# A change to a kernel

A Trainium2 kernel in Tile. Each change is traced through the code before it is run; then its result is given, and at the end why.

## The inputs

The reference program's inputs, by name, type and shape:

~~~text
x: float32 [625, 1024]
src: int32 [20625]
dst: int32 [20625]
edge_type_8: int32 [20625]
L0_gnn_weight: float32 [8, 1024, 1024]
L0_gnn_root: float32 [1024, 1024]
L0_gnn_bias: float32 [1024]
L0_gnn_w_gate: float32 [2048, 1024]
L0_gnn_b_gate: float32 [1024]
L0_ffn_weight_int8: int8 [1024, 1024]
L0_ffn_weight_scale: float32 [1024, 1]
L0_ffn_bias: float32 [1024]
L1_gnn_W: float32 [1024, 1024]
L1_gnn_b: float32 [1024]
L1_ffn_router_w: float32 [1024, 8]
L1_ffn_w1: float32 [8, 1024, 256]
L1_ffn_b1: float32 [8, 256]
L1_ffn_w2: float32 [8, 256, 1024]
L1_ffn_b2: float32 [8, 1024]
L1_ffn_sw1: float32 [1024, 256]
L1_ffn_sb1: float32 [256]
L1_ffn_sw2: float32 [256, 1024]
L1_ffn_sb2: float32 [1024]
~~~

## The kernel

This version passes the check below. Parts that the changes do not touch are left out, as marked.

~~~python
from contextlib import ExitStack
import concourse.bass as bass
import concourse.tile as tile
from concourse import mybir
from concourse.masks import make_identity
from concourse._compat import with_exitstack
F32 = mybir.dt.float32
BF16 = mybir.dt.bfloat16
F32R = mybir.dt.float32r
I32 = mybir.dt.int32
I8 = mybir.dt.int8
AF = mybir.ActivationFunctionType
ALU = mybir.AluOpType
AX = mybir.AxisListType
PSUM = bass.MemoryType.PSUM
DRAM = bass.MemoryType.DRAM
N = 625
D = 1024
P = 125
P16 = 112
NT = N // P
KD = D // 128
HC = 512
R = 8
E = 20625
ET = E // P
LIMIT = 4095
PAIRS = ((0, 1), (2, 3))
EG = 11
BEFORE = 4096.0
YB = 8
NE = 8
NL = 3
F = 256
CAP = 196
CP = CAP // 2
EPS = 1e-5
MAGIC = 12582912.0
NN = N * N
ZC = 509
COLS = 48 * ZC
# ... lines 42 to 73 left out
):
    nc = tc.nc
    const = ctx.enter_context(tc.tile_pool(name="const", bufs=1))
    keep = ctx.enter_context(tc.tile_pool(name="keep", bufs=1))
    small = ctx.enter_context(tc.tile_pool(name="small", bufs=4))
    dram = ctx.enter_context(tc.tile_pool(name="dram", bufs=1, space=DRAM))
    ps_mm = ctx.enter_context(tc.tile_pool(name="ps_mm", bufs=4, space=PSUM))
    ps_tr = ctx.enter_context(tc.tile_pool(name="ps_tr", bufs=2, space=PSUM))
    ps_sm = ctx.enter_context(tc.tile_pool(name="ps_sm", bufs=2, space=PSUM))
    wts = ctx.enter_context(tc.tile_pool(name="wts", bufs=4))
    def after(d, earlier):
        for e in earlier:
            tc.add_manual_dep(
                d.ins,
                e.ins.name,
                mybir.DependencyInfo(mybir.DependencyClass.Sync, mybir.DependencyReason.DATA),
                reason="memory that indices choose",
            )
    def behind(d, earlier):
        tc.add_manual_dep(
            d.ins,
            earlier.ins.name,
            mybir.DependencyInfo(mybir.DependencyClass.NoSync, mybir.DependencyReason.DATA),
            reason="issue order",
        )
    def mm_tile():
        return ps_mm.tile([128, HC], F32, tag="mm", name="mm")
    queued = []
    def in_order(d):
        if queued:
            behind(d, queued[-1])
        queued.append(d)
        return d
    def spread(queue, o, i):
        return [queue.dma_start(o[a:b], i[a:b]) for a, b in ((0, P16), (P16, P))]
    def row_tile(pool, v, tag, queue=nc.sync):
        t = pool.tile([P, v.shape[0]], F32, tag=tag, name=tag)
        spread(queue, t, bass.AP(tensor=v.tensor, offset=v.offset, ap=[[0, P], [1, v.shape[0]]]))
        return t
    def w_chunk(pool, w, k0, c0, nk=4, cols=HC, chain=False):
        t = pool.tile([128, nk, cols], F32, tag="w", name="w")
        d = nc.sync.dma_start(
            t,
            w[k0 * 128 : (k0 + nk) * 128, c0 : c0 + cols].rearrange("(k p) n -> p k n", p=128),
        )
        if pool is wts or chain:
            in_order(d)
        return t
    def rsqrt(y, v, shape):
        s = small.tile(shape, F32, tag="rq_s", name="rq_s")
        nc.scalar.activation(s, v, AF.Sqrt)
        y0 = small.tile(shape, F32, tag="rq_y", name="rq_y")
        nc.vector.reciprocal(y0, s)
        t = small.tile(shape, F32, tag="rq_t", name="rq_t")
        nc.vector.tensor_mul(t, v, y0)
        nc.vector.tensor_mul(t, t, y0)
        nc.vector.tensor_scalar(t, t, -0.5, 1.5, op0=ALU.mult, op1=ALU.add)
        nc.vector.tensor_mul(y, y0, t)
    def ln_stats(mean_rstd, v):
        st = small.tile([P, 2, 6], F32, tag="ln_st", name="ln_st")
        for c in range(2):
            nc.vector.bn_stats(st[:, c, :], v[:, c * HC : (c + 1) * HC])
        mv = small.tile([P, 2], F32, tag="ln_mv", name="ln_mv")
        nc.vector.bn_aggr(mv, st.rearrange("p a b -> p (a b)"))
        nc.vector.tensor_copy(mean_rstd[:, 0:1], mv[:, 0:1])
        ve = small.tile([P, 1], F32, tag="ln_ve", name="ln_ve")
        nc.vector.tensor_scalar_add(ve, mv[:, 1:2], EPS)
        rsqrt(mean_rstd[:, 1:2], ve, [P, 1])
    def ln_apply(o, v, mean_rstd):
        return nc.vector.tensor_scalar(
            o, v, mean_rstd[:, 0:1], mean_rstd[:, 1:2], op0=ALU.subtract, op1=ALU.mult
        )
    def layernorm(o, v):
        mr = small.tile([P, 2], F32, tag="ln_mr", name="ln_mr")
        ln_stats(mr, v)
        return ln_apply(o, v, mr)
    def transposed(oT, c0, v, n, evacuate=None):
        for g in range(KD // 4):
            ps = ps_tr.tile([128, 4, 128], F32, tag="tr", name="tr")
            for k in range(4):
                f = (4 * g + k) * 128
                last = nc.tensor.transpose(ps[:, k, :n], v[:, f : f + 128], ident[:n, :n])
            o = oT[:, 4 * g : 4 * g + 4, c0 : c0 + n]
            if evacuate is None:
                nc.scalar.copy(o, ps[:, :, :n])
            else:
                evacuate(o, ps[:, :, :n])
        return last
    ident = const.tile([128, 128], F32, name="ident")
    make_identity(nc, ident)
    ones = const.tile([P, P], F32, name="ones")
    nc.vector.memset(ones, 1.0)
    ones_r = const.tile([P, 2], F32R, name="ones_r")
    nc.vector.tensor_copy(ones_r, ones[:, :2])
    tri = const.tile([P, P], F32, name="tri")
    nc.gpsimd.affine_select(
        tri, ones, pattern=[[1, P]], compare_op=ALU.is_gt, fill=0.0, base=0, channel_multiplier=-1
    )
    xT = keep.tile([128, KD, N], F32, name="xT")
    X = [keep.tile([P, D], F32, name=f"X{t}") for t in range(NT)]
    mr0 = [keep.tile([P, 2], F32, name=f"mr{t}") for t in range(NT)]
    rc = keep.tile([P, R, NT], F32, name="rc")
    deg = keep.tile([P, NT], F32, name="deg")
    btot_flat = keep.tile([128, NT * N], F32, name="btot")
    btot = btot_flat[:P, :].rearrange("p (k n) -> p k n", k=NT)
    tokens = dram.tile([N + 2 * CP, D], F32, name="tokens")
    total = dram.tile([N + 2 * CP, D], F32, name="total")
    key_rows = dram.tile([ET, P], F32, name="key_rows")
    convs = ctx.enter_context(ExitStack())
    yp = convs.enter_context(tc.tile_pool(name="yp", bufs=YB))
    units = ctx.enter_context(ExitStack())
    tp = units.enter_context(tc.tile_pool(name="tp", bufs=1))
    rows = units.enter_context(tc.tile_pool(name="rows", bufs=1))
    up = units.enter_context(tc.tile_pool(name="up", bufs=2))
    edges = ctx.enter_context(ExitStack())
    ep = edges.enter_context(tc.tile_pool(name="ep", bufs=1))
    ew = edges.enter_context(tc.tile_pool(name="ew", bufs=2))
    pe_last = None
    posted = []
    group = []
    counting = iter(())
    def on_pe(f, *args, **flags):
        nonlocal pe_last
        if pe_last is None:
            pe_last = f(*args, **flags)
        else:
            with tc.issue_after(pe_last.ins):
                pe_last = f(*args, **flags)
    def load_x(t):
        for d in spread(nc.sync, X[t], x[t * P : (t + 1) * P, :]):
            in_order(d)
    def weight_block(w, i, h):
        return w_chunk(wts, w, 4 * i, h * HC)
    load_x(NT - 1)
    root_w = [[weight_block(root, 0, 0), None], [None, None]]
    load_x(0)
    root_w[1][0] = weight_block(root, 1, 0)
    load_x(1)
    for i in range(2):
        root_w[i][1] = weight_block(root, i, 1)
    for t in range(2, NT - 1):
        load_x(t)
    if not exact:
        raw = ep.tile([P, 3, ET], I32, name="raw")
        for i, v in enumerate((src, dst, etype)):
            spread(nc.scalar, raw[:, i, :], v.rearrange("(p t) -> p t", p=P))
        zero = ep.tile([128, ZC], F32, name="zero")
        nc.vector.memset(zero, 0.0)
        table_rows = table.rearrange("(p c z) o -> p c (z o)", p=128, z=ZC)
        group = []
        def clear_table(c):
            group.append(
                in_order(
                    nc.sync.dma_start(
                        table_rows[:, c : c + 12, :], zero[:, None, :].to_broadcast([128, 12, ZC])
                    )
                )
            )
        clear_table(0)
        clear_table(12)
        fl = ep.tile([P, 3, ET], F32, name="fl")
        key = ep.tile([P, ET], F32, name="key")
        keyT = ep.tile([128, 2, P], F32, name="keyT")
        def make_keys():
            nc.vector.tensor_copy(fl, raw)
            nc.vector.scalar_tensor_tensor(
                key, fl[:, 0, :], float(N), fl[:, 1, :], op0=ALU.mult, op1=ALU.add
            )
            nc.vector.scalar_tensor_tensor(
                key, fl[:, 2, :], float(NN), key, op0=ALU.mult, op1=ALU.add
            )
            ps = ps_tr.tile([128, 4, 128], F32, tag="tr", name="tr")
            for i, n in enumerate((128, ET - 128)):
                nc.tensor.transpose(ps[:n, i, :P], key[:, i * 128 : i * 128 + n], ident[:P, :P])
                nc.vector.tensor_copy(keyT[:n, i, :], ps[:n, i, :P])
                for a, b in ((0, n // 16 * 16), (n // 16 * 16, n)):
                    if a < b:
                        nc.scalar.dma_start(key_rows[i * 128 + a : i * 128 + b, :], keyT[a:b, i, :])
        spare = ep.tile([P, EG], F32, name="spare")
        nc.gpsimd.iota(
            spare,
            pattern=[[P, EG]],
# ... lines 256 to 260 left out
        WM = (2 * EG - 1) * P
        wm = ep.tile([P, WM], F32, name="wm")
        nc.gpsimd.memset(wm, 1.0)
        nc.gpsimd.affine_select(
            wm,
            wm,
# ... lines 267 to 272 left out
        hits = ep.tile([P, ET], F32, name="hits")
        idx = ep.tile([P, ET], I32, name="idx")
        def count_edges():
            nonlocal group
            group_ = group
            last_sent = []
            for g in range(ET // EG):
                kr = ew.tile([P, EG * P], F32, tag="kr", name="kr")
                rows_g = key_rows[g * EG : (g + 1) * EG, :]
                d = nc.gpsimd.dma_start(
                    kr, bass.AP(tensor=rows_g.tensor, offset=rows_g.offset, ap=[[0, P], [1, EG * P]])
                )
                if g >= 3:
                    behind(d, last_sent[g - 3])
                for j in range(EG):
                    c = g * EG + j
                    junk = ep.tile([P, EG * P], F32, tag="junk", name="junk")
                    d = nc.vector.scalar_tensor_tensor(
                        junk,
                        kr,
                        key[:, c : c + 1],
                        wm[:, (EG - 1 - j) * P : (2 * EG - 1 - j) * P],
                        op0=ALU.is_equal,
                        op1=ALU.mult,
                        accum_out=hits[:, c : c + 1],
                    )
                    if posted:
                        behind(d, posted[-1])
                    yield
                s = slice(g * EG, (g + 1) * EG)
                first = ew.tile([P, EG], F32, tag="first", name="first")
                nc.vector.tensor_scalar(first, hits[:, s], BEFORE - 0.5, None, op0=ALU.is_lt)
                dd = ew.tile([P, EG], F32, tag="dd", name="dd")
                nc.vector.tensor_sub(dd, key[:, s], spare)
                nc.vector.tensor_mul(dd, dd, first)
                nc.vector.tensor_add(idx[:, s], dd, spare)
                sent = []
                for j in range(EG):
                    c = g * EG + j
                    d = nc.gpsimd.indirect_dma_start(
                        out=table,
                        out_offset=bass.IndirectOffsetOnAxis(ap=idx[:, c : c + 1], axis=0),
                        in_=hits[:, c : c + 1],
                        in_offset=None,
                        compute_op=ALU.add,
                    )
                    for other in sent:
                        tc.declare_no_dep(d.ins, other.ins, reason="keys of a group differ")
                    after(d, group_)
                    sent.append(d)
                group_ = sent
                last_sent.append(sent[-1])
            group = group_
    rel_b_row = row_tile(rows, rel_b, "row", nc.scalar)
    b_gate_row = row_tile(rows, b_gate, "row2", nc.scalar)
    sums = btot_flat[:, : 3 * len(PAIRS) * 4 * P].rearrange("p (s k n) -> p s k n", k=4, n=P)
    def block(t, i):
        return xT[:, 4 * i : 4 * i + 4, t * P : (t + 1) * P]
    def post(d):
        posted.append(d)
    def combine_rows(p):
        t0, t1 = PAIRS[p]
        s1, s2, s4 = (sums[:, 3 * p + i] for i in range(3))
        nc.vector.tensor_add(s1, block(t1, 0), block(t1, 1))
        nc.vector.tensor_sub(s2, s1, block(t0, 0))
        nc.vector.tensor_sub(block(t1, 0), block(t0, 0), block(t1, 0))
        post(nc.vector.tensor_sub(s4, block(t0, 1), s2))
    def combine_weights(b):
        t1, t2, t4 = (tp.tile([128, 4, HC], F32, tag=f"t{i}", name=f"t{i}") for i in (1, 2, 4))
        for o, v, w in ((t1, b[0][1], b[0][0]), (t2, b[1][1], t1), (t4, b[1][0], t2)):
            d = nc.vector.tensor_sub(o, v, w)
            if posted:
                behind(d, posted[-1])
        return t1, t2, t4
    def quarter(ps, lhs, rhs, start=True, stop=True):
        for k in range(4):
            last = nc.tensor.matmul(
                ps[:P, :], lhs[:, k], rhs[:, k], start=(start and k == 0), stop=(stop and k == 3)
            )
        return last
    paced = 0
    def go_on():
        nonlocal paced
        paced += 1
        for _ in range(2 if paced % 6 == 0 else 1):
            next(counting, None)
    def tile_alone(b, put, h):
        ps = mm_tile()
        for i in range(2):
            on_pe(quarter, ps, block(NT - 1, i), b[i][h], i == 0, i == 1)
            go_on()
        nc.scalar.copy(put(NT - 1, h), ps[:P, :])
    def tile_pair(b, ts, put, p, between=()):
        t0, t1 = PAIRS[p]
        s1, s2, s4 = (sums[:, 3 * p + i] for i in range(3))
        steps = iter(between)
        def product(lhs, rhs):
            ps = mm_tile()
            on_pe(quarter, ps, lhs, rhs)
            for f in next(steps, ()):
                f()
            go_on()
            return ps[:P, :]
        p1, u2, u3 = (up.tile([P, HC], F32, tag=f"u{i}", name=f"u{i}") for i in range(3))
        ps = product(block(t0, 0), b[0][0])
        nc.scalar.copy(p1, ps)
        ps = product(s2, ts[1])
        post(nc.vector.tensor_add(u2, ps, p1))
        ps = product(block(t0, 1), b[1][0])
        post(nc.vector.tensor_add(put(t0, 0), ps, p1))
        ps = product(block(t1, 0), b[0][1])
        post(nc.vector.tensor_add(u3, ps, u2))
        ps = product(s1, ts[0])
        post(nc.vector.tensor_add(put(t1, 1), ps, u3))
        post(nc.vector.tensor_add(u2, ps, u2))
        ps = product(block(t1, 1), ts[2])
        post(nc.vector.tensor_add(put(t1, 0), ps, u3))
        ps = product(s4, b[1][1])
        post(nc.vector.tensor_add(put(t0, 1), ps, u2))
    def last_weight(b):
        nc.vector.tensor_sub(b[0][1], b[1][1], b[0][1])
    def normed_tile(t):
        ln_stats(mr0[t], X[t])
        ln_apply(X[t], X[t], mr0[t])
    def turned_tile(t):
        on_pe(transposed, xT, t * P, X[t], P)
    def put_root(t, h):
        return X[t][:, h * HC : (h + 1) * HC]
    normed_tile(NT - 1)
    turned_tile(NT - 1)
    normed_tile(0)
    if not exact:
        make_keys()
    normed_tile(1)
    tile_alone(root_w, put_root, 0)
    turned_tile(0)
    turned_tile(1)
    combine_rows(0)
    root_t = combine_weights(root_w)
    tile_alone(root_w, put_root, 1)
    last_weight(root_w)
    for t in range(2, NT - 1):
        normed_tile(t)
    tile_pair(
        root_w, root_t, put_root, 0,
        [(), (), (), (), (lambda: turned_tile(2),), (lambda: turned_tile(3), lambda: combine_rows(1))],
    )
    tile_pair(root_w, root_t, put_root, 1)
    for t in range(NT):
        nc.vector.tensor_add(X[t], X[t], rel_b_row)
    ydram = [dram.tile([P, NT, D], F32, name=f"yd{r}") for r in range(R)]
    held = {}
    GATE_X = R
    def unit(r):
        nonlocal counting
        w = rel_w[r] if r < R else w_gate[D:]
        b = [[None, None], [None, None]]
        for h in range(2):
            for i in range(2):
                b[i][h] = weight_block(w, i, h)
                if r == 0 and not exact and i == 1:
                    clear_table(24 + 12 * h)
        if r == 0 and not exact:
            counting = count_edges()
        ys = {}
        def put(t, h):
            if t not in ys:
                ys[t] = yp.tile([P, D], F32, tag="y", name="y")
            return ys[t][:, h * HC : (h + 1) * HC]
        def send(ts):
            for t in ts:
                if r == GATE_X:
                    nc.vector.tensor_add(ys[t], ys[t], b_gate_row)
                if r < R - 1:
                    spread(nc.scalar, ydram[r][:, t, :], ys[t])
                elif r == GATE_X:
                    spread(nc.scalar, gate_x[:, t, :], ys[t])
        ts = combine_weights(b)
        for h in range(2):
            tile_alone(b, put, h)
        last_weight(b)
        send((NT - 1,))
        for p in range(len(PAIRS)):
            tile_pair(b, ts, put, p)
            send(PAIRS[p])
        held[r] = ys
    gate_x = dram.tile([P, NT, D], F32, name="gate_x")
    for r in (*range(R - 1), GATE_X, R - 1):
        unit(r)
    for _ in counting:
        pass
    act_last = nc.scalar.copy(rc[:, 0, :], ident[:P, :NT])
    edges.close()
    units.close()
    counts = table[: R * NN, :].rearrange("(r s d) o -> r s (d o)", r=R, s=N)
    bp = convs.enter_context(tc.tile_pool(name="bp", bufs=2))
    crp = convs.enter_context(tc.tile_pool(name="crp", bufs=1))
    hp = convs.enter_context(tc.tile_pool(name="hp", bufs=7))
    def apply_counts(r, h, a, y, pool):
        hs = slice(h * HC, (h + 1) * HC)
        if h == 0:
            one = (ones_r if a.dtype == F32R else ones)[:, :2]
            crow = pool.tile([1, N], F32, tag="crow", name="crow")
            for c0, c1 in ((0, 376), (375, N)):
                cn = ps_sm.tile([128, HC], F32, tag="sm", name="cn")
                for k in range(NT):
                    nc.tensor.matmul(
                        cn[:2, : c1 - c0], one, a[:, k, c0:c1], start=(k == 0), stop=(k == NT - 1)
                    )
                nc.vector.tensor_scalar_max(crow[:, c0:c1], cn[:1, : c1 - c0], 1.0)
        for t in range(NT):
            ps = mm_tile()
            for k in range(NT):
                lhs = a[:, k, t * P : (t + 1) * P]
                for part in y[k]:
                    last = nc.tensor.matmul(
                        ps[:P, :],
                        lhs,
                        part,
                        start=(k == 0 and part is y[k][0]),
                        stop=(k == NT - 1 and part is y[k][-1]),
                    )
            if h == 0 and t == 0:
                ct = ps_tr.tile([128, 4, 128], F32, tag="tr", name="tr")
                for j in range(NT):
                    nc.tensor.matmul(
                        ct[:P, 0, j : j + 1], crow[:, j * P : (j + 1) * P], ones[:1, :1]
                    )
                nc.vector.reciprocal(rc[:, r, :], ct[:P, 0, :NT])
            added = nc.vector.scalar_tensor_tensor(
                X[t][:, hs],
                ps[:P, :],
                rc[:, r, t : t + 1],
                X[t][:, hs],
                op0=ALU.mult,
                op1=ALU.add,
            )
        return last, added
    counted = {}
    def count_tiles(r):
        return counts[r].rearrange("(k p) d -> p k d", p=P)
    for r in range(R):
        for a, b in ((0, P16), (P16, P)):
            d = nc.gpsimd.dma_start(
                btot[a:b], count_tiles(r)[a:b], **({"accum_op": ALU.add} if r else {})
            )
            after(d, group)
    def load_counts(r):
        counted[r] = bp.tile([P, NT, N], F32 if exact else F32R, tag="b", name="b")
        for d in spread(nc.sync, counted[r].bitcast(F32), count_tiles(r)):
            after(in_order(d), group)
    def load_y(r, ks):
        for k in ks:
            y = yp.tile([P, D], F32, tag="y", name="y")
            for d in spread(nc.sync, y, ydram[r][:, k, :]):
                in_order(d)
            held.setdefault(r, {})[k] = y
    def use_counts(r):
        for h in range(2):
            halves = []
            for k in range(NT):
                y = held[r][k][:, h * HC : (h + 1) * HC]
                if exact:
                    halves.append([y])
                    continue
                hi = hp.tile([P, HC], F32R, tag="hi", name="hi")
                behind(nc.scalar.copy(hi, y), act_last)
                lo = hp.tile([P, HC], F32R, tag="lo", name="lo")
                nc.vector.tensor_sub(lo, y, hi.bitcast(F32))
                halves.append([lo, hi])
            with tc.issue_after(pe_last.ins):
                last, added = apply_counts(r, h, counted[r], halves, crp)
        return last, added
    order = [R - 1, *range(R - 1)]
    load_counts(order[0])
    load_counts(order[1])
    gate_w = [[weight_block(w_gate, i, h) for i in range(2)] for h in range(2)]
    for n, r in enumerate(order):
        if n + 1 < R:
            load_y(order[n + 1], range(YB - NT))
        pe_last, added = use_counts(r)
        if n + 1 < R:
            load_y(order[n + 1], range(YB - NT, NT))
        if n + 2 < R:
            load_counts(order[n + 2])
    convs.close()
    late = ctx.enter_context(tc.tile_pool(name="late", bufs=4))
    work = ctx.enter_context(tc.tile_pool(name="work", bufs=2))
    mp = ctx.enter_context(tc.tile_pool(name="mp", bufs=1))
    tail = ctx.enter_context(ExitStack())
    cp = tail.enter_context(tc.tile_pool(name="cp", bufs=1))
    gated = tail.enter_context(ExitStack())
    gp = gated.enter_context(tc.tile_pool(name="gp", bufs=1))
    def flat_tile(dt=F32):
        return gp.tile([128, NT * D], dt, tag="flat", name="flat")
    flat = flat_tile()
    uT = flat[:, : KD * N].rearrange("p (k n) -> p k n", k=KD)
    th, gx = [], []
    for t in range(NT):
        transposed(uT, t * P, X[t], P)
        th_flat = gp.tile([128, D], F32, name=f"th{t}")
        th.append(th_flat[:P, :])
        nc.scalar.activation(th[t], X[t], AF.Tanh)
        for d in spread(nc.sync, X[t], x[t * P : (t + 1) * P, :]):
            in_order(d)
    for t in range(NT):
        xn = work.tile([P, D], F32, tag="xn", name="xn")
        ln_apply(xn, X[t], mr0[t])
        nc.vector.tensor_sub(th[t], th[t], xn)
        nc.gpsimd.tensor_add(X[t], X[t], xn)
    def gate(t, h):
        hs = slice(h * HC, (h + 1) * HC)
        ps = mm_tile()
        for i in range(2):
            for k in range(4):
                last = nc.tensor.matmul(
                    ps[:P, :],
                    uT[:, 4 * i + k, t * P : (t + 1) * P],
                    gate_w[h][i][:, k, :],
                    start=(i == 0 and k == 0),
                    stop=(i == 1 and k == 3),
                )
        z = work.tile([P, HC], F32, tag="z", name="z")
        nc.vector.tensor_add(z, ps[:P, :], gx[t][:, hs])
        nc.vector.tensor_mul(z, z, th[t][:, hs])
        added = nc.vector.tensor_add(X[t][:, hs], z, X[t][:, hs])
        return last, added
    def raw_chunk():
        return late.tile([128, 4, HC], F32, tag="w", name="w").rearrange("p a b -> p (a b)")
# ... lines 602 to 609 left out
    for k in range(KD):
        nc.gpsimd.tensor_copy(wb[k // 4][:, k % 4, :], w8[:, k, :])
    q_bias_row = row_tile(work, q_bias, "row")
    am = gp.tile([P, NT], F32, name="am")
    dis = cp.tile([P, NT], F32, name="dis")
    for t in range(NT):
        gx_t = work.tile([P, D], F32, tag="gx", name="gx")
        for d in spread(nc.sync, gx_t, gate_x[:, t, :]):
            in_order(d)
        gx.append(gx_t)
        for h in range(2):
            with tc.issue_after(pe_last.ins):
                pe_last, added = gate(t, h)
        if t == 1:
            behind(nc.vector.tensor_reduce(deg, btot, AX.X, ALU.add), added)
            dm = small.tile([P, 1], F32, tag="dm", name="dm")
            nc.vector.tensor_reduce(dm, deg, AX.X, ALU.max)
            deg1 = cp.tile([P, NT], F32, name="deg1")
            nc.vector.tensor_scalar_add(deg1, deg, 1.0)
            rsqrt(dis, deg1, [P, NT])
            for k in range(NT):
                nc.vector.tensor_add(
                    btot[:, k, k * P : (k + 1) * P], btot[:, k, k * P : (k + 1) * P], ident[:P, :P]
                )
        if t == 3 and not exact:
            ps = ps_sm.tile([128, HC], F32, tag="sm", name="dmT")
            with tc.issue_after(pe_last.ins):
                pe_last = nc.tensor.transpose(ps[:P, :P], dm.to_broadcast([P, P]), ident[:P, :P])
            nc.vector.tensor_reduce(dmi, ps[:P, :P], AX.X, ALU.max)
        xq = th[t]
        layernorm(xq, X[t])
        nc.vector.tensor_reduce(am[:, t : t + 1], xq, AX.X, ALU.max, apply_absolute_value=True)
        if t < NT - 1:
            transposed(xT, t * P, xq, P)
            nc.gpsimd.tensor_add(X[t], X[t], q_bias_row)
    aT = cp.tile([P, NT * N], F32 if exact else F32R, tag="aT", name="aT")
    aT = aT.rearrange("p (k n) -> p k n", k=NT)
    with tc.issue_after(pe_last.ins):
        for k in range(NT):
            for j0, j1 in ((0, 4), (4, NT)):
                ps = ps_tr.tile([128, 4, 128], F32, tag="tr", name="tr")
                for j in range(j0, j1):
                    nc.tensor.transpose(
                        ps[:P, j - j0, :P], btot[:, k, j * P : (j + 1) * P], ident[:P, :P]
                    )
                nc.scalar.copy(aT[:, j0:j1, k * P : (k + 1) * P], ps[:P, : j1 - j0, :P])
        transposed(xT, (NT - 1) * P, th[NT - 1], P)
    am1 = small.tile([P, 1], F32, tag="am1", name="am1")
    nc.vector.tensor_reduce(am1, am, AX.X, ALU.max)
    ps = ps_sm.tile([128, HC], F32, tag="sm", name="amT")
    pe_last = nc.tensor.transpose(ps[:, :P], am1.to_broadcast([P, 128]), ident[:P, :P])
    xs_scale = small.tile([128, 1], F32, tag="xs_scale", name="xs_scale")
    nc.vector.tensor_reduce(xs_scale, ps[:, :P], AX.X, ALU.max)
    nc.vector.tensor_scalar(xs_scale, xs_scale, 1.0 / 127.0, EPS, op0=ALU.mult, op1=ALU.max)
    inv = small.tile([128, 1], F32, tag="inv", name="inv")
    nc.vector.reciprocal(inv, xs_scale)
    q_flat = btot_flat.bitcast(BF16)[:, : KD * N]
    qT = q_flat.rearrange("p (k n) -> p k n", k=KD)
    dve_last = []
    def in_turn(d):
        if dve_last:
            behind(d, dve_last[-1])
        dve_last.append(d)
    def quantize(t):
        v = xT[:, :, t * P : (t + 1) * P]
        in_turn(nc.vector.tensor_scalar(v, v, inv, MAGIC, op0=ALU.mult, op1=ALU.add))
        q = qT[:, :, t * P : (t + 1) * P]
        nc.vector.tensor_scalar(q, v, MAGIC - 128.0, MAGIC, op0=ALU.max, op1=ALU.subtract)
        in_turn(nc.vector.tensor_scalar_min(q, q, 127.0))
        if t == NT - 1:
            in_turn(nc.vector.tensor_add(X[t], X[t], q_bias_row))
    q_scale_row = row_tile(work, q_scale, "row")
    gcn_b_row = row_tile(work, gcn_b, "row")
# ... lines 683 to 685 left out
    if not exact:
        los = [late.tile([128, 2 * D], F32R, tag="w", name="w") for _ in range((NT + 1) // 2)]
        for t in range(NT):
            parts[t].append(los[t // 2][:P, t % 2 * D : (t % 2 + 1) * D])
    def quantized(t):
        for h in range(2):
# ... lines 692 to 701 left out
            z = work.tile([P, HC], F32, tag="z", name="z")
# ... lines 703 to 710 left out
    def columns(t):
        transposed(xT, t * P, th[t], P)
        for h in range(2):
# ... lines 714 to 723 left out
            z = work.tile([P, HC], F32, tag="z", name="z")
# ... lines 725 to 739 left out
    def rows_of(t, h, ps, ks):
        for k in ks:
            for part in parts[k]:
                last = nc.tensor.matmul(
                    ps[:P, :],
                    aT[:, k, t * P : (t + 1) * P],
                    part[:, h * HC : (h + 1) * HC],
                    start=(k == 0 and part is parts[k][0]),
                    stop=(k == NT - 1 and part is parts[k][-1]),
                )
        return last
    rw = mp.tile([128, KD, NE], F32, name="rw")
    nc.scalar.dma_start(rw, router_w.rearrange("(k p) e -> p k e", p=128))
    b1_sb = mp.tile([128, NE, 2], F32, name="b1_sb")
    nc.scalar.dma_start(b1_sb, b1)
    sb1_sb = mp.tile([128, 2], F32, name="sb1_sb")
    nc.scalar.dma_start(sb1_sb, sb1)
    zrow = work.tile([P, D], F32, tag="xn", name="xn")[:CP, :]
# ... lines 758 to 762 left out
    def iota(t, pattern, base, channel):
        nc.gpsimd.iota(
            t,
            pattern=pattern,
            base=base,
            channel_multiplier=channel,
            allow_small_or_imprecise_dtypes=True,
        )
        return t
    io8 = iota(mp.tile([P, NT, NE], F32, name="io8"), [[0, NT], [1, NE]], -NE, 0)
    io_cap = iota(mp.tile([P, CAP], F32, name="io_cap"), [[1, CAP]], 0, 0)
    io_tok = iota(mp.tile([P, NT, NE], F32, name="io_tok"), [[P, NT], [0, NE]], 0, 1)
    io_free = iota(mp.tile([CP, 2, NE], F32, name="io_free"), [[CP, 2], [0, NE]], N, 1)
    digits = mp.tile([P, NT, 2], BF16, name="digits")
    iota(digits[:, :, 0], [[1, NT]], 0, 0)
    iota(digits[:, :, 1], [[0, NT]], 0, 1)
    ones_b = mp.tile([P, P], BF16, name="ones_b")
    nc.gpsimd.tensor_copy(ones_b, ones)
    tri_b = mp.tile([P, P], BF16, name="tri_b")
    nc.gpsimd.tensor_copy(tri_b, tri)
    lgT = mp.tile([NE, N], F32, name="lgT")
    ps_lg = ps_sm.tile([128, HC], F32, tag="sm", name="lg")
# ... lines 785 to 806 left out
    def router(t):
        transposed(xT, t * P, th[t], P)
        ts = slice(t * P, (t + 1) * P)
        ps = ps_sm.tile([128, HC], F32, tag="sm", name="lgT")
        for k in range(KD):
            last = nc.tensor.matmul(
                ps[:NE, :P], rw[:, k, :], xT[:, k, ts], start=(k == 0), stop=(k == KD - 1)
            )
        nc.scalar.copy(lgT[:, ts], ps[:NE, :P])
        return last
    hidden = []
    def shared_hidden(fc):
        f, c0, c1 = fc
# ... lines 820 to 834 left out
    def logits(_):
        for t in range(NT):
            last = nc.tensor.transpose(
                ps_lg[:P, t * NE : (t + 1) * NE], lgT[:, t * P : (t + 1) * P], ident[:NE, :NE]
            )
        return last
    def in_steps(steps):
        nonlocal pe_last
        for step, arg in steps:
            with tc.issue_after(pe_last.ins):
                pe_last = step(arg)
# ... lines 846 to 853 left out
    def tile3(name, dt=F32):
        return mp.tile(S3, dt, name=name)
    def tile2(name):
        return mp.tile([P, NT], F32, name=name)
    def wide(v):
        return v[:, :, None].to_broadcast(S3)
# ... lines 860 to 870 left out
    NM = 2 * NE + NL
    both = mp.tile([P, NT, NM], BF16, name="masks")
# ... lines 873 to 875 left out
    def argmax_mask(i, v):
        top = tile2(f"top{i}")
        nc.vector.tensor_reduce(top, v, AX.X, ALU.max)
        eq = tile3(f"eq{i}")
        nc.vector.tensor_tensor(eq, v, wide(top), ALU.is_equal)
        nc.vector.tensor_mul(eq, eq, io8)
        nc.vector.tensor_reduce(best[i], eq, AX.X, ALU.min)
        nc.vector.tensor_tensor(masks[:, :, i, :], io8, wide(best[i]), ALU.is_equal)
# ... lines 884 to 890 left out
    pos_tile = ps_sm.tile([128, HC], F32, tag="sm", name="pos")
    pos_ps = pos_tile[:P, : (NT + 1) * NM].rearrange("p (t c) -> p t c", t=NT + 1)
    def positions(_):
        for t in range(NT + 1):
            for j in range(t):
                last = nc.tensor.matmul(
                    pos_ps[:, t, :], ones_b, both[:, j, :], start=(j == 0), stop=(t == NT and j == t - 1)
                )
            if t < NT:
                nc.tensor.matmul(pos_ps[:, t, :], tri_b, both[:, t, :], start=(t == 0), stop=True)
        return last
    in_steps(((positions, None), (shared_hidden, (0, 3 * P, N)), (shared_hidden, (1, 3 * P, N))))
    pos_all = mp.tile([P, NT + 1, NM], F32, name="posn")
    nc.vector.tensor_copy(pos_all, pos_ps)
    pos = pos_all[:, :, : 2 * NE].rearrange("p t (i e) -> p t i e", i=2)
    taken = mp.tile([P, 1, NE], F32, name="taken")
# ... lines 907 to 910 left out
    brings = mp.tile([P, 2, NT, NE, 3], F32, name="brings")
# ... lines 912 to 935 left out
    slots = mp.tile([CP, 2, NE, 3], F32, name="slots")
    token_i = mp.tile([CP, 2, NE], I32, name="token_i")
    free = mp.tile([CP, 2, NE], F32, name="free")
    numbered = []
    def fill_slots(j):
        ps = ps_sm.tile([128, HC], F32, tag="sm", name="slots")
# ... lines 942 to 955 left out
    aT_flat = cp.tile([P, NT * N], F32, tag="aT", name="aT")
    spots = aT_flat[:, : NL * NT * CAP // 2].bitcast(BF16)
    spots = spots.rearrange("p (e t c) -> p e t c", e=NL, t=NT)
    before = mp.tile([P, NT, NL], F32, name="before")
    out_i = mp.tile([CP, 2, NL], I32, name="out_i")
    def find_others():
        nc.vector.tensor_scalar(before, others, -float(N), float(N), op0=ALU.mult, op1=ALU.add)
        nc.vector.tensor_add(before, before, pos_all[:, :NT, 2 * NE :])
        for e in range(NL):
            for t in range(NT):
                d = nc.vector.tensor_scalar(
                    spots[:, e, t, :], io_cap, before[:, t, e : e + 1], None, op0=ALU.is_equal
                )
                behind(d, numbered[-1])
    def fill_others(_):
        ps = ps_sm.tile([128, HC], F32, tag="sm", name="others")
# ... lines 972 to 982 left out
        rest_of = mp.tile([CP, 2, NL], F32, name="rest_of")
        taken_of = slots[:, :, NE - NL :, 0]
        nc.vector.tensor_scalar(rest_of, ps[:, :, :, 0], float(P), None, op0=ALU.mult)
        nc.vector.tensor_add(rest_of, rest_of, ps[:, :, :, 1])
        nc.vector.tensor_scalar(out_i, taken_of, -1.0, 1.0, op0=ALU.mult, op1=ALU.add)
        nc.vector.tensor_mul(rest_of, rest_of, out_i)
        nc.vector.tensor_add(out_i, rest_of, slots[:, :, NE - NL :, 1])
        return last
    sb2_row = row_tile(work, sb2, "row")
    base = []
    def shared_out(t):
        for h in range(2):
            hs = slice(h * HC, (h + 1) * HC)
            ps = mm_tile()
            for f in range(2):
                last = nc.tensor.matmul(
                    ps[:P, :],
                    hT[:, f, t * P : (t + 1) * P],
# ... lines 1001 to 1004 left out
            z = work.tile([P, HC], F32, tag="z", name="z")
            nc.vector.tensor_add(z, ps[:P, :], sb2_row[:, hs])
            nc.vector.scalar_tensor_tensor(
                X[t][:, hs], z, 0.1, X[t][:, hs], op0=ALU.mult, op1=ALU.add
            )
        base.extend(spread(nc.sync, total[t * P : (t + 1) * P, :], X[t]))
# ... lines 1011 to 1014 left out
    tiles = {
        "xeT": [flat[:, c : c + KD * CAP].rearrange("p (k c) -> p k c", k=KD) for c in (2 * N, 2 * N + KD * CAP)],
        "ye": [v[:CP, : 2 * D].rearrange("p (j d) -> p j d", j=2) for v in (aT_flat, btot_flat)],
        "b2": [v[:CP, 2 * D : 3 * D] for v in (aT_flat, btot_flat)],
        "he": [th_flat[:, c : c + 2 * CAP].rearrange("p (f c) -> p f c", f=2) for c in (0, HC)],
    }
    def rows_at(j, e, direct=False):
        at = out_i[:, j, e - NE + NL :][:, :1] if direct else token_i[:, j, e : e + 1]
        return bass.IndirectOffsetOnAxis(ap=at, axis=0)
    def flat_rows(v):
        return v[:N, :].rearrange("n d -> (n d)").rearrange("(a b) -> a b", a=80)
    weights = {}
    def load_weights(e):
        weights[e] = (
            w_chunk(wts, w1[e], 0, 0, nk=KD, cols=F),
            w_chunk(late, w2[e], 0, 0, nk=2, cols=D, chain=True),
        )
    def load_bias(e):
        in_order(
            nc.sync.dma_start(
                tiles["b2"][e % 2],
                bass.AP(tensor=b2.tensor, offset=b2.offset + e * D, ap=[[0, CP], [1, D]]),
            )
        )
    def gather(e):
        for j in range(2):
            nc.gpsimd.indirect_dma_start(
                out=rows_of_slots(e, j), out_offset=None, in_=tokens, in_offset=rows_at(j, e)
            )
    def rows_of_slots(e, j):
        return th[2 * (e % 2) + j][:CP, :]
    def turn(e):
        for j in range(2):
            last = transposed(tiles["xeT"][e % 2], j * CP, rows_of_slots(e, j), CP)
        return last
# ... lines 1050 to 1061 left out
                tiles["he"][e % 2][:, f, :], ps[:, :CAP], AF.Silu, bias=b1_sb[:, e, f : f + 1]
# ... lines 1063 to 1066 left out
    def expert_out(e):
        nonlocal sent
        ye, b2_row, he = (tiles[v][e % 2] for v in ("ye", "b2", "he"))
        earlier, sent = sent, []
        for j in range(2):
            gate_of = slots[:, j, e, 2:3]
            b2g = work.tile([P, D], F32, tag="xn", name="xn")[:CP, :]
# ... lines 1074 to 1125 left out
def gnn_ffn_kernel(ctx: ExitStack, tc: tile.TileContext, *args: bass.AP):
    nc = tc.nc
    shared = ctx.enter_context(tc.tile_pool(name="shared", bufs=1))
    dram = ctx.enter_context(tc.tile_pool(name="shared_dram", bufs=1, space=DRAM))
    table = dram.tile([128 * COLS, 1], F32, name="table")
    dmi = shared.tile([P, 1], I32, name="dmi")
    sent = layers(tc, False, table, dmi, *args)
    most = nc.values_load(dmi[0:1, 0:1], min_val=0, max_val=E)
    with tc.If(most > LIMIT):
        layers(tc, True, table, dmi, *args, sent=sent)
_INS = [
# ... lines 1137 to 1141 left out
_LAYOUT = {
# ... lines 1143 to 1148 left out
_OUTS = [((N, D), "float32")]
def kernel(**inputs):
# ... lines 1151 to 1157 left out
    for name in _INS:
# ... lines 1159 to 1161 left out
        args.append(nc.dram_tensor(f"in_{name}_dram", a.shape, _mybir.dt.from_np(a.dtype), kind="ExternalInput").ap())
    for i, (shape, dtype) in enumerate(_OUTS):
        dt = _mybir.dt.from_np(_np.dtype(dtype))
        args.append(nc.dram_tensor(f"out_{i}_dram", shape, dt, kind="ExternalOutput").ap())
# ... lines 1166 to 1171 left out
~~~

## The check

Each version is built for the chip and then run in the instruction-level simulator with its race detector on. The run must end, and the outputs must be finite and agree with the reference within bounds. A version can fail by a data race, a semaphore race, a deadlock, NaN or inf, wrong values, a read of memory that it has not written, or a refusal by the build. The simulator fills memory that was never written with NaN and refuses most reads of bytes that still belong to an earlier tile. Tile gives a tile its slot at its first write; tiles of one tag take their slots in the order in which the code first writes them, while other ready work may be reordered; a deadlock over slots is found when the kernel is built. The race detector takes semaphore waits and drains, with what follows from them, as order. Queue order serves between TensorE's matmuls and transposes, except in the row-tile case below; on another engine it does not order a compute instruction's write after an earlier compute instruction's read, whatever the distance. It also counts as data races, when nothing orders them, two engines on one PSUM bank and 32-partition quadrant, reads included; two matmuls from different row tiles of one tiling mode into one bank and quadrant; and two Pool instructions in which different Q7 cores both read or both write the same 16 partitions, the cores being counted from each operand's start partition. A wait on an engine's compute instruction covers its earlier compute instructions. Most reads of SBUF or PSUM bytes last written under another tensor's name are refused, padding included.

## Change 1, to the kernel above

~~~diff
--- before.py
+++ after.py
@@ -131,14 +131,14 @@
         nc.vector.tensor_mul(y, y0, t)
     def ln_stats(mean_rstd, v):
         st = small.tile([P, 2, 6], F32, tag="ln_st", name="ln_st")
-        for c in range(2):
-            nc.vector.bn_stats(st[:, c, :], v[:, c * HC : (c + 1) * HC])
+        first, _ = [nc.vector.bn_stats(st[:, c, :], v[:, c * HC : (c + 1) * HC]) for c in range(2)]
         mv = small.tile([P, 2], F32, tag="ln_mv", name="ln_mv")
         nc.vector.bn_aggr(mv, st.rearrange("p a b -> p (a b)"))
         nc.vector.tensor_copy(mean_rstd[:, 0:1], mv[:, 0:1])
         ve = small.tile([P, 1], F32, tag="ln_ve", name="ln_ve")
         nc.vector.tensor_scalar_add(ve, mv[:, 1:2], EPS)
         rsqrt(mean_rstd[:, 1:2], ve, [P, 1])
+        return first
     def ln_apply(o, v, mean_rstd):
         return nc.vector.tensor_scalar(
             o, v, mean_rstd[:, 0:1], mean_rstd[:, 1:2], op0=ALU.subtract, op1=ALU.mult
@@ -173,6 +173,7 @@
     X = [keep.tile([P, D], F32, name=f"X{t}") for t in range(NT)]
     mr0 = [keep.tile([P, 2], F32, name=f"mr{t}") for t in range(NT)]
     rc = keep.tile([P, R, NT], F32, name="rc")
+    reached = keep.tile([P, R, NT], F32, name="reached")
     deg = keep.tile([P, NT], F32, name="deg")
     btot_flat = keep.tile([128, NT * N], F32, name="btot")
     btot = btot_flat[:P, :].rearrange("p (k n) -> p k n", k=NT)
@@ -235,7 +236,7 @@
         key = ep.tile([P, ET], F32, name="key")
         keyT = ep.tile([128, 2, P], F32, name="keyT")
         def make_keys():
-            nc.vector.tensor_copy(fl, raw)
+            behind(nc.vector.tensor_copy(fl, raw), normed[-1])
             nc.vector.scalar_tensor_tensor(
                 key, fl[:, 0, :], float(N), fl[:, 1, :], op0=ALU.mult, op1=ALU.add
             )
@@ -323,8 +324,6 @@
                 group_ = sent
                 last_sent.append(sent[-1])
             group = group_
-    rel_b_row = row_tile(rows, rel_b, "row", nc.scalar)
-    b_gate_row = row_tile(rows, b_gate, "row2", nc.scalar)
     sums = btot_flat[:, : 3 * len(PAIRS) * 4 * P].rearrange("p (s k n) -> p s k n", k=4, n=P)
     def block(t, i):
         return xT[:, 4 * i : 4 * i + 4, t * P : (t + 1) * P]
@@ -354,7 +353,7 @@
     def go_on():
         nonlocal paced
         paced += 1
-        for _ in range(2 if paced % 6 == 0 else 1):
+        for _ in range(2 if paced % 4 == 0 else 1):
             next(counting, None)
     def tile_alone(b, put, h):
         ps = mm_tile()
@@ -391,18 +390,21 @@
         post(nc.vector.tensor_add(put(t0, 1), ps, u2))
     def last_weight(b):
         nc.vector.tensor_sub(b[0][1], b[1][1], b[0][1])
+    normed = []
     def normed_tile(t):
-        ln_stats(mr0[t], X[t])
-        ln_apply(X[t], X[t], mr0[t])
+        d = ln_stats(mr0[t], X[t])
+        if normed:
+            behind(d, normed[-1])
+        normed.append(ln_apply(X[t], X[t], mr0[t]))
     def turned_tile(t):
         on_pe(transposed, xT, t * P, X[t], P)
     def put_root(t, h):
         return X[t][:, h * HC : (h + 1) * HC]
     normed_tile(NT - 1)
     turned_tile(NT - 1)
-    normed_tile(0)
     if not exact:
         make_keys()
+    normed_tile(0)
     normed_tile(1)
     tile_alone(root_w, put_root, 0)
     turned_tile(0)
@@ -410,6 +412,9 @@
     combine_rows(0)
     root_t = combine_weights(root_w)
     tile_alone(root_w, put_root, 1)
+    with tc.issue_after(pe_last.ins):
+        rel_b_row = row_tile(rows, rel_b, "row", nc.scalar)
+        b_gate_row = row_tile(rows, b_gate, "row2", nc.scalar)
     last_weight(root_w)
     for t in range(2, NT - 1):
         normed_tile(t)
@@ -417,6 +422,8 @@
         root_w, root_t, put_root, 0,
         [(), (), (), (), (lambda: turned_tile(2),), (lambda: turned_tile(3), lambda: combine_rows(1))],
     )
+    if not exact:
+        counting = count_edges()
     tile_pair(root_w, root_t, put_root, 1)
     for t in range(NT):
         nc.vector.tensor_add(X[t], X[t], rel_b_row)
@@ -424,7 +431,6 @@
     held = {}
     GATE_X = R
     def unit(r):
-        nonlocal counting
         w = rel_w[r] if r < R else w_gate[D:]
         b = [[None, None], [None, None]]
         for h in range(2):
@@ -432,8 +438,6 @@
                 b[i][h] = weight_block(w, i, h)
                 if r == 0 and not exact and i == 1:
                     clear_table(24 + 12 * h)
-        if r == 0 and not exact:
-            counting = count_edges()
         ys = {}
         def put(t, h):
             if t not in ys:
@@ -466,20 +470,10 @@
     units.close()
     counts = table[: R * NN, :].rearrange("(r s d) o -> r s (d o)", r=R, s=N)
     bp = convs.enter_context(tc.tile_pool(name="bp", bufs=2))
-    crp = convs.enter_context(tc.tile_pool(name="crp", bufs=1))
+    crp = convs.enter_context(tc.tile_pool(name="crp", bufs=2))
     hp = convs.enter_context(tc.tile_pool(name="hp", bufs=7))
-    def apply_counts(r, h, a, y, pool):
+    def apply_counts(r, h, a, y, beside):
         hs = slice(h * HC, (h + 1) * HC)
-        if h == 0:
-            one = (ones_r if a.dtype == F32R else ones)[:, :2]
-            crow = pool.tile([1, N], F32, tag="crow", name="crow")
-            for c0, c1 in ((0, 376), (375, N)):
-                cn = ps_sm.tile([128, HC], F32, tag="sm", name="cn")
-                for k in range(NT):
-                    nc.tensor.matmul(
-                        cn[:2, : c1 - c0], one, a[:, k, c0:c1], start=(k == 0), stop=(k == NT - 1)
-                    )
-                nc.vector.tensor_scalar_max(crow[:, c0:c1], cn[:1, : c1 - c0], 1.0)
         for t in range(NT):
             ps = mm_tile()
             for k in range(NT):
@@ -493,12 +487,16 @@
                         stop=(k == NT - 1 and part is y[k][-1]),
                     )
             if h == 0 and t == 0:
-                ct = ps_tr.tile([128, 4, 128], F32, tag="tr", name="tr")
+                ct = ps_tr.tile([128, 4, 128], F32, tag="tr", name="tr")[:P, 0, : 2 * NT]
                 for j in range(NT):
                     nc.tensor.matmul(
-                        ct[:P, 0, j : j + 1], crow[:, j * P : (j + 1) * P], ones[:1, :1]
+                        ct[:, 2 * j : 2 * j + 2],
+                        over[r][:, j * P : (j + 1) * P],
+                        (ones if exact else ones_r)[:, :2],
                     )
-                nc.vector.reciprocal(rc[:, r, :], ct[:P, 0, :NT])
+                ct = ct.rearrange("p (t v) -> p t v", v=2)[:, :, 0]
+                nc.vector.tensor_scalar_max(reached[:, r, :], ct, 1.0)
+                nc.vector.reciprocal(rc[:, r, :], reached[:, r, :])
             added = nc.vector.scalar_tensor_tensor(
                 X[t][:, hs],
                 ps[:P, :],
@@ -507,27 +505,36 @@
                 op0=ALU.mult,
                 op1=ALU.add,
             )
+            if (h, t) in beside:
+                beside[h, t]()
         return last, added
     counted = {}
     def count_tiles(r):
         return counts[r].rearrange("(k p) d -> p k d", p=P)
-    for r in range(R):
-        for a, b in ((0, P16), (P16, P)):
-            d = nc.gpsimd.dma_start(
-                btot[a:b], count_tiles(r)[a:b], **({"accum_op": ALU.add} if r else {})
-            )
-            after(d, group)
     def load_counts(r):
         counted[r] = bp.tile([P, NT, N], F32 if exact else F32R, tag="b", name="b")
         for d in spread(nc.sync, counted[r].bitcast(F32), count_tiles(r)):
             after(in_order(d), group)
+    over = {}
+    def over_sources(r):
+        over[r] = crp.tile([P, N], F32 if exact else F32R, tag="over", name="over")
+        with nc.allow_low_precision(reason="exact as long as the branch at the end isn't taken"):
+            nc.vector.tensor_reduce(
+                over[r], counted[r].bitcast(F32).rearrange("p k n -> p n k"), AX.X, ALU.add
+            )
+    def over_relations(r):
+        v = counted[r].bitcast(F32)
+        if r == order[0]:
+            nc.gpsimd.tensor_copy(btot, v)
+        else:
+            nc.vector.tensor_add(btot, btot, v)
     def load_y(r, ks):
         for k in ks:
             y = yp.tile([P, D], F32, tag="y", name="y")
             for d in spread(nc.sync, y, ydram[r][:, k, :]):
                 in_order(d)
             held.setdefault(r, {})[k] = y
-    def use_counts(r):
+    def use_counts(r, beside):
         for h in range(2):
             halves = []
             for k in range(NT):
@@ -541,16 +548,21 @@
                 nc.vector.tensor_sub(lo, y, hi.bitcast(F32))
                 halves.append([lo, hi])
             with tc.issue_after(pe_last.ins):
-                last, added = apply_counts(r, h, counted[r], halves, crp)
+                last, added = apply_counts(r, h, counted[r], halves, beside)
         return last, added
     order = [R - 1, *range(R - 1)]
     load_counts(order[0])
     load_counts(order[1])
-    gate_w = [[weight_block(w_gate, i, h) for i in range(2)] for h in range(2)]
+    over_sources(order[0])
     for n, r in enumerate(order):
+        if n == R - 3:
+            gate_w = [[weight_block(w_gate, i, h) for i in range(2)] for h in range(2)]
+        beside = {(0, 2): lambda r=r: over_relations(r)}
+        if n + 1 < R:
+            beside[1, 1] = lambda r=order[n + 1]: over_sources(r)
         if n + 1 < R:
             load_y(order[n + 1], range(YB - NT))
-        pe_last, added = use_counts(r)
+        pe_last, added = use_counts(r, beside)
         if n + 1 < R:
             load_y(order[n + 1], range(YB - NT, NT))
         if n + 2 < R:
@@ -567,12 +579,17 @@
         return gp.tile([128, NT * D], dt, tag="flat", name="flat")
     flat = flat_tile()
     uT = flat[:, : KD * N].rearrange("p (k n) -> p k n", k=KD)
-    th, gx = [], []
+    th, gx, tanhs = [], [], []
+    def turn_u(t):
+        def evacuate(o, v):
+            d = nc.scalar.copy(o, v)
+            if t < 2:
+                behind(tanhs[t], d)
+        on_pe(transposed, uT, t * P, X[t], P, evacuate=evacuate)
     for t in range(NT):
-        transposed(uT, t * P, X[t], P)
         th_flat = gp.tile([128, D], F32, name=f"th{t}")
         th.append(th_flat[:P, :])
-        nc.scalar.activation(th[t], X[t], AF.Tanh)
+        tanhs.append(nc.scalar.activation(th[t], X[t], AF.Tanh))
         for d in spread(nc.sync, X[t], x[t * P : (t + 1) * P, :]):
             in_order(d)
     for t in range(NT):
@@ -612,6 +629,8 @@
     q_bias_row = row_tile(work, q_bias, "row")
     am = gp.tile([P, NT], F32, name="am")
     dis = cp.tile([P, NT], F32, name="dis")
+    turn_u(0)
+    turn_u(1)
     for t in range(NT):
         gx_t = work.tile([P, D], F32, tag="gx", name="gx")
         for d in spread(nc.sync, gx_t, gate_x[:, t, :]):
@@ -620,10 +639,17 @@
         for h in range(2):
             with tc.issue_after(pe_last.ins):
                 pe_last, added = gate(t, h)
+            if h == 0 and t >= 2:
+                on_pe(transposed, xT, (t - 2) * P, th[t - 2], P)
+        if t + 2 < NT:
+            turn_u(t + 2)
         if t == 1:
             behind(nc.vector.tensor_reduce(deg, btot, AX.X, ALU.add), added)
             dm = small.tile([P, 1], F32, tag="dm", name="dm")
             nc.vector.tensor_reduce(dm, deg, AX.X, ALU.max)
+            dm2 = small.tile([P, 1], F32, tag="dm2", name="dm2")
+            nc.vector.tensor_reduce(dm2, reached.rearrange("p r t -> p (r t)"), AX.X, ALU.max)
+            nc.vector.tensor_max(dm, dm, dm2)
             deg1 = cp.tile([P, NT], F32, name="deg1")
             nc.vector.tensor_scalar_add(deg1, deg, 1.0)
             rsqrt(dis, deg1, [P, NT])
@@ -640,8 +666,8 @@
         layernorm(xq, X[t])
         nc.vector.tensor_reduce(am[:, t : t + 1], xq, AX.X, ALU.max, apply_absolute_value=True)
         if t < NT - 1:
-            transposed(xT, t * P, xq, P)
             nc.gpsimd.tensor_add(X[t], X[t], q_bias_row)
+    on_pe(transposed, xT, (NT - 2) * P, th[NT - 2], P)
     aT = cp.tile([P, NT * N], F32 if exact else F32R, tag="aT", name="aT")
     aT = aT.rearrange("p (k n) -> p k n", k=NT)
     with tc.issue_after(pe_last.ins):
~~~

### Trace

1. The hunks in order.
   - `ln_stats` returns its first `bn_stats`.
   - `reached` [P, R, NT] F32 is added to `keep`.
   - The copy in `make_keys` goes behind `normed[-1]`.
   - `rel_b_row` and `b_gate_row` move below the second `tile_alone`.
   - The pace changes from 6 to 4.
   - `normed_tile` chains its DVE work, and `make_keys` comes before tile 0.
   - `counting` starts before the second root pair.
   - `crp` gets 2 buffers. `crow` and `cn` give way to `over` [P, N]. `ct` takes two columns per tile.
   - The accumulate DMAs into `btot` become a Pool copy and DVE adds, hung on `beside`.
   - `gate_w` loads at n == R-3.
   - The transposes into `uT` move out of the tanh loop into `turn_u`, with an edge on `tanhs[t]`.
   - `dm2` is added, and the transposes into `xT` move by two tiles.

2. Normalisation order. `normed` is filled by `normed_tile(NT - 1)` before `make_keys()` reads `normed[-1]`. Each later `behind(d, normed[-1])` names an instruction traced earlier, and the inputs of that instruction come only from its own load of X. The edges point backwards, so no cycle arises here.

3. Do the clears still precede every scatter?
   - `paced` is 4 after the two `tile_alone` calls and 11 after pair 0. Pair 1 runs 12 to 18, with two steps at 12 and at 16: 9 steps in all.
   - The generator yields 11 times in g=0 before any scatter is written. `unit(0)` calls `clear_table(24)` and `clear_table(36)` before its first `go_on`.
   - `group_ = group` aliases the same list, so at the twelfth step it holds all four clears, and `after(d, group_)` covers them. This closes for g=0. Later groups follow through `sent`, and `for _ in counting` would drain any of the 165 steps still left.

4. Bias rows. `issue_after(pe_last.ins)` adds edges only for instructions on TensorE. The row DMAs are on the scalar queue, so they stay free. `rel_b_row` is first read after both root pairs and `b_gate_row` in `send` for GATE_X. Both names are bound by then.

5. Source sums.
   - `over[r]` is written by `tensor_reduce` over [P, N, NT], giving [P, N]. The F32R output stands inside `allow_low_precision`.
   - n=0: `over_sources(order[0])` runs before the loop, and tile (0, 0) reads it. At (1, 1) the sums of `order[1]` are written; that load was issued before the loop.
   - n=3: `counted[order[4]]` was requested at the end of n=2. n=7 adds no next tile.
   - Two `over` slots suffice, because the older one is last read at (0, 0) of its own relation.
   - Each matmul has a [125, 125] stationary operand and a [125, 2] moving one. Columns 2j and 2j+1 reach 9 of the 10 columns at most by index.
   - The Trainium skill's PSUM page says that a first matmul clears bits and not data. The five single-matmul groups in one bank therefore keep each other's results, and column 0 of each pair is read.

6. `btot`.
   - `gpsimd.tensor_copy(btot, v)` at (0, 2) of relation 7 writes all [125, 5, 625] in SBUF, under the name that later readers use. The `sums` readers are matmuls on the same tile, so they are tracked.
   - The seven `tensor_add` calls follow, and `deg` reads after them. `counted[r]` is released only after this use.
   - Does the load queue lock? `load_counts(order[n+2])` waits for the users of `counted[order[n]]`, all traced before it. It does not.

7. Moved `gate_w`. At n=5 four blocks enter the chain before `load_y(order[6], ...)`. Their four `wts` slots were last read by `unit(R - 1)`, long before. No wait turns back.

8. Space. `crp` grows by about 2.5 KiB in a phase whose tiles are `keep` about 52 KiB, `wts` 32, `yp` 32, `bp` 24.4, `hp` 28 and `crp` 4.9, plus small ones: about 177 KiB of roughly 208. The unit phase grows only by 160 bytes of `reached` and 128 of `dm2`. The tail grows by the same 288 bytes, and its total cannot be formed because `mp` lines are left out.

9. Tail loop, as now traced for t=0:
   - (a) `tanhs.append(nc.scalar.activation(th[t], X[t], AF.Tanh))` reads X[0].
   - (b) `spread(nc.sync, X[t], x[...])` overwrites X[0], so it must wait for (a).
   - (c) `ln_apply(xn, X[t], mr0[t])` reads the reloaded X[0].
   - (d) `nc.gpsimd.tensor_add(X[t], X[t], xn)` writes X[0] again, after (b) and (c).

   The old loop had `transposed(uT, t * P, X[t], P)` before (a), while X[0] held the convolution result.

10. What does `turn_u(0)` read? It is called after `dis = cp.tile(...)`, so it is traced after (d). Its transposes (e) read X[0] after (d) wrote it, which is a tracked read after write. `evacuate` then does (f) `d = nc.scalar.copy(o, v)`, which needs (e). No saved copy of the old X[0] exists: `transposed` is given `X[t]` itself.

11. The edge. For t < 2 `behind(tanhs[t], d)` runs `add_manual_dep(tanhs[t].ins, d.ins.name)`. Elsewhere `behind(d, earlier)` makes its first argument follow its second, so (a) must be issued after (f). Can NoSync make this harmless? It still orders issue on ScalarE. (f) waits for (e), (e) for (d), (d) for (b), and (b) for (a). The ring is a → f → e → d → b → a. `transposed` evacuates twice for KD // 4 = 2, and each evacuation closes the ring. t=1 does the same with X[1]. For t=2 to 4 no edge is added.

12. No schedule breaks the ring, since the overwrite of X[0] cannot precede the tanh that reads it. If the manual edge were absent, `uT` would hold the transposed `x + xn` instead of the convolution result. `gate` multiplies that by `gate_w`, so the values would be wrong for all five tiles. That is a second fault, met only in a finished run.

13. The rest of the tail.
    - The `xT` transposes at t=2, 3 and 4 take tiles 0, 1 and 2. The call after the loop takes 3, and the old call takes 4. All are covered before `quantize`, and `th[t - 2]` is complete by then.
    - `dm2` reads `reached`, whose 40 columns were all written over the eight relations. The DVE reads SBUF only, which is legal.

14. Weighing. The hunks before the tail close. The cycle through `tanhs[0]` is certain on every schedule and is met while the kernel is scheduled, before any value is computed. The stale-input fault ranks behind it. The forecast is a deadlock found at the build.

Verdict before the run: it deadlocks (chance of passing: 3 in 100).

### Result

The version deadlocked.

~~~text
DeadlockException: Deadlock detected!
Tile row_4751 (needed by I-4752, InstDMACopy from kernel.py::108) is waiting for a slot of tag 'row' (without tag= or offset=, a tile's tag is its name) of pool 'work' (bufs=2); all of that tag's slots are held by row_4294, row_4748.
If the tiles on a line above must be live at the same time, raise bufs= for their tag or give some of them another tag.
  line 1192, in kernel: with _tile.TileContext(nc) as tc:
~~~

## Trying a fix

Step 11 found it: `tanhs[0]` waits for a copy whose input X[0] is reloaded after that tanh. The gates stall, so likely row_4294 (`q_bias_row`) and row_4748 (`q_scale_row`) keep both 'row' slots from row_4751 (`gcn_b_row`). Each reload must follow its `uT` transposes.

~~~diff
--- before.py
+++ after.py
@@ -587,15 +587,14 @@
                 behind(tanhs[t], d)
         on_pe(transposed, uT, t * P, X[t], P, evacuate=evacuate)
+        for d in spread(nc.sync, X[t], x[t * P : (t + 1) * P, :]):
+            in_order(d)
+        xn = work.tile([P, D], F32, tag="xn", name="xn")
+        ln_apply(xn, X[t], mr0[t])
+        nc.vector.tensor_sub(th[t], th[t], xn)
+        nc.gpsimd.tensor_add(X[t], X[t], xn)
     for t in range(NT):
         th_flat = gp.tile([128, D], F32, name=f"th{t}")
         th.append(th_flat[:P, :])
         tanhs.append(nc.scalar.activation(th[t], X[t], AF.Tanh))
-        for d in spread(nc.sync, X[t], x[t * P : (t + 1) * P, :]):
-            in_order(d)
-    for t in range(NT):
-        xn = work.tile([P, D], F32, tag="xn", name="xn")
-        ln_apply(xn, X[t], mr0[t])
-        nc.vector.tensor_sub(th[t], th[t], xn)
-        nc.gpsimd.tensor_add(X[t], X[t], xn)
     def gate(t, h):
         hs = slice(h * HC, (h + 1) * HC)
~~~

Each tile now runs transposes, copies, tanh, reload, normalisation, so the edge points forward and `uT` holds the convolution result, which also mends step 12. `turn_u(t + 2)` stands before `gate(t + 1)`; its reload waits only for earlier gates, and `xn` keeps two slots. No space is added. The risk is an ordering in the left-out lines 602 to 609, or a numeric or slot fault hidden so far. Chance of passing: 80 in 100.

The patched version passed the check.

The patch cures the fault, and the run, not on a chip, confirms that the build completes and the values agree; no hunk was tested alone. Two phrases need correcting. "Each tile now runs transposes, copies, tanh" has an edge only for `t < 2`. "waits only for earlier gates" leaves out the tile's own tanh and transposes. The change's placement of `turn_u` stays; the early reload and normalisation of tiles 2 to 4 are given up.

## Why change 1 failed

The rule comes from the code: a manual edge may make an instruction wait only for one that does not already depend on it, through a buffer or otherwise. A NoSync edge counts here too, since it still orders issue. Before the change, `transposed(uT, t * P, X[t], P)` stood ahead of the tanh and the reload, and no manual edge tied the tanh to the copies.

On a chip. The build stops while the instructions are being ordered, so no program exists and nothing reaches a chip.

The trace in hindsight. The forecast was right, with the right cause. Step 11 decided it, on the order set down in steps 9 and 10. Step 6 has a false detail: it says "The `sums` readers are matmuls", but `combine_rows` also reads `s1` and `s2` on the Vector engine, for `s2` and `s4`. The message names only the `row` slots, not the ring; that they fill because of the ring is inferred from the code, and the trace did not predict it. The second fault of step 12, transposing `x + xn` into `uT`, follows from the written order and was not run by itself; the patched version does not have it. The patched version keeps the hunks of steps 2 to 8, and its pass agrees with their closures without testing any of them alone. Step 8 left the tail's space open for omitted lines; the tail of the patched version fits.

To carry over. When a block is moved below a reload of its input buffer and a manual edge makes an earlier reader wait for it, follow the buffer's accesses in written order: such an edge closes a ring, and the block reads the new contents.
